# A change to a kernel

A Trainium2 kernel in Tile for eight cores. Each change is traced through the code before it is run; then its result is given, and at the end why.

## The inputs

From the reference program:

~~~python
kernel_name = 'mk_macaron_d2_jaxref_r8_be6ae6'
~~~

The reference program's inputs, by name, type and shape, before any split over the cores:

~~~text
L0_attn_x: bfloat16 [16, 512, 128]
L0_attn_WQ: bfloat16 [128, 128]
L0_attn_WK: bfloat16 [128, 128]
L0_attn_WV: bfloat16 [128, 128]
L0_ffn_Wg: bfloat16 [128, 8]
L0_ffn_bg: bfloat16 [8]
L0_ffn_W1: bfloat16 [8, 128, 512]
L0_ffn_b1: bfloat16 [8, 512]
L0_ffn_W2: bfloat16 [8, 512, 128]
L0_ffn_b2: bfloat16 [8, 128]
L1_attn_W_in: bfloat16 [512, 128]
L1_attn_conv_w1: bfloat16 [256, 4]
L1_attn_conv_b1: bfloat16 [256]
L1_attn_conv_w2: bfloat16 [256, 4]
L1_attn_conv_b2: bfloat16 [256]
L1_attn_conv_gates: bfloat16 [2]
L1_attn_W_x: bfloat16 [96, 256]
L1_attn_W_dt: bfloat16 [256, 64]
L1_attn_b_dt: bfloat16 [256]
L1_attn_A_log: bfloat16 [256, 16]
L1_attn_D_param: bfloat16 [256]
L1_attn_W_out: bfloat16 [128, 256]
L1_ffn_gate_w: bfloat16 [128, 8]
L1_ffn_w1: bfloat16 [8, 128, 512]
L1_ffn_b1: bfloat16 [8, 512]
L1_ffn_w2: bfloat16 [8, 512, 128]
L1_ffn_b2: bfloat16 [8, 128]
L1_ffn_gamma: bfloat16 [128]
L1_ffn_beta: bfloat16 [128]
~~~

## The kernel

This version passes the check below. Parts that the changes do not touch are left out, as marked.

~~~python
import concourse.bass as bass
import concourse.tile as tile
from concourse import mybir
from concourse.masks import make_identity
A = mybir.AluOpType
F = mybir.ActivationFunctionType
AX = mybir.AxisListType
BF = mybir.dt.bfloat16
FH = mybir.dt.float16
F32 = mybir.dt.float32
I32 = mybir.dt.int32
U32 = mybir.dt.uint32
CAP = 2458.0
EPS = 1e-5
NEG = -1.0e30
ALL = [list(range(8))]
def input_shard_spec():
    return {"L0_attn_x": (("core_a", "core_b", "hbm"), None, None)}
def kernel(tc, ins, outs):
    from contextlib import ExitStack
    nc = tc.nc
    V, S, G, PE, SP = nc.vector, nc.scalar, nc.gpsimd, nc.tensor, nc.sync
    out = outs[0]
    es = ExitStack()
    with es:
# ... lines 26 to 33 left out
        ygp = es.enter_context(tc.sbuf_pool(name="ygp", bufs=2))
        mm = es.enter_context(tc.psum_pool(name="mm", bufs=2))
        yp = es.enter_context(tc.psum_pool(name="yp", bufs=2))
        ap_ = es.enter_context(tc.psum_pool(name="ac", bufs=2))
        mp = es.enter_context(tc.psum_pool(name="mp", bufs=2))
        dram = es.enter_context(tc.tile_pool(name="dr", bufs=1, space=bass.MemoryType.DRAM))
        pid = V.partition_id()
        xin = ins["L0_attn_x"]
        xb = [w1p.tile([128, 4, 128], BF, name=f"xk0{h}") for h in range(2)]
        for h in range(2):
            SP.dma_start(out=xb[h][:], in_=xin[h, :, :].rearrange("(p j) d -> p j d", j=4))
        def load(name, shape, ap, dt=BF):
            t = cst.tile(shape, dt, name=name)
            SP.dma_start(out=t[:], in_=ap)
            return t
# ... lines 49 to 53 left out
        b2r = [None, None]
        def load_moe(i, pre, w1, b1, w2, b2):
            W1[i] = cst.tile([128, 8, 512], BF, name=f"W1_{i}")
            W2[i] = cst.tile([128, 8, 4, 128], BF, name=f"W2_{i}")
            b1b[i] = load(f"b1b{i}", [128, 8, 4], ins[b1][:, :].rearrange("e (p c) -> p e c", c=4))
            b2r[i] = cst.tile([32, 4, 128], BF, name=f"b2r{i}")
            G.memset(b2r[i][:], 0.0)
            for q in range(4):
                SP.dma_start(out=W1[i][:, 2 * q : 2 * q + 2, :], in_=ins[w1][2 * q : 2 * q + 2, :, :].rearrange("e d f -> d e f"))
                SP.dma_start(out=W2[i][:, 2 * q : 2 * q + 2, :, :], in_=ins[w2][2 * q : 2 * q + 2, :, :].rearrange("e (p c) d -> p e c d", c=4))
            for j in range(4):
                SP.dma_start(out=b2r[i][8 * j : 8 * j + 8, j, :], in_=ins[b2][:, :])
        load_moe(0, "L0", "L0_ffn_W1", "L0_ffn_b1", "L0_ffn_W2", "L0_ffn_b2")
        WQ = load("WQ", [128, 128], ins["L0_attn_WQ"][:, :])
        WK = load("WK", [128, 128], ins["L0_attn_WK"][:, :])
        WV = load("WV", [128, 128], ins["L0_attn_WV"][:, :])
# ... lines 70 to 83 left out
        idf = cst.tile([128, 128], F32, name="idf")
        make_identity(nc, idf[:])
        idb = cst.tile([128, 128], BF, name="idb")
        idh = cst.tile([128, 128], FH, name="idh")
        G.tensor_copy(out=idb[:], in_=idf[:])
        G.tensor_copy(out=idh[:], in_=idf[:])
        onesb = cst.tile([128, 128], BF, name="onesb")
        G.memset(onesb[:], 1.0)
        U = cst.tile([128, 128], BF, name="U")
        G.affine_select(out=U[:], in_=onesb[:], pattern=[[1, 128]], compare_op=A.is_gt, fill=0.0, base=0, channel_multiplier=-1)
        cmask = cst.tile([128, 128], BF, name="cmask")
        G.memset(cmask[:], 0.0)
        G.affine_select(out=cmask[:], in_=cmask[:], pattern=[[-1, 128]], compare_op=A.is_ge, fill=NEG, base=0, channel_multiplier=1)
        iota8 = cst.tile([128, 8], F32, name="iota8")
        G.iota(iota8[:], pattern=[[1, 8]], base=0, channel_multiplier=0, allow_small_or_imprecise_dtypes=True)
        rtab = cst.tile([128, 16], F32, name="rtab")
        G.memset(rtab[:, 0:8], 1.0)
        G.memset(rtab[:, 8:16], 0.0)
        rlt = cst.tile([128, 8], F32, name="rlt")
        V.tensor_copy(out=rlt[:], in_=rtab[:, bass.ds(8 - pid, 8)])
        def tof(src, shape, name):
            t = cst.tile(shape, F32, name=name)
            G.tensor_copy(out=t[:], in_=src[:])
            return t
# ... lines 108 to 112 left out
        x = [cst.tile([128, 4, 128], F32, name=f"x{h}") for h in range(2)]
        for h in range(2):
            G.tensor_copy(out=x[h][:], in_=xb[h][:])
        def rsqrt(v, n):
            y = wk.tile([128, n], F32, name="rs_y")
            t = wk.tile([128, n], F32, name="rs_t")
            V.tensor_scalar(out=y[:].bitcast(I32), in0=v[:].bitcast(I32), scalar1=1, scalar2=None, op0=A.arith_shift_right)
            V.tensor_scalar(out=y[:].bitcast(I32), in0=y[:].bitcast(I32), scalar1=-1.0, scalar2=float(0x5F3759DF), op0=A.mult, op1=A.add)
            for _ in range(2):
                V.scalar_tensor_tensor(out=t[:], in0=y[:], scalar=-0.5, in1=y[:], op0=A.mult, op1=A.mult)
                V.tensor_tensor(out=t[:], in0=t[:], in1=v[:], op=A.mult)
                V.scalar_tensor_tensor(out=y[:], in0=t[:], scalar=1.5, in1=y[:], op0=A.add, op1=A.mult)
            return y
        epsq = cst.tile([128, 2], F32, name="epsq")
        G.memset(epsq[:, 0:1], EPS)
        G.memset(epsq[:, 1:2], EPS * EPS)
        def ln(h, dt, double=False, act=False, src=None):
            src = x[h] if src is None else src
            st = wk.tile([128, 4, 6], F32, name="ln_st")
            mv = wk.tile([128, 4, 2], F32, name="ln_mv")
# ... lines 133 to 138 left out
            if act:
                r = wk.tile([128, n], F32, name="ln_ra")
                lv = wk.tile([128, n], F32, name="ln_lv")
# ... lines 142 to 145 left out
            else:
                ve = wk.tile([128, n], F32, name=f"ln_ve{n}")
# ... lines 148 to 152 left out
            xn = f2p.tile([128, 4, 128], F32, name="f2k") if dt == F32 else wk.tile([128, 4, 128], dt, name="xnh")
            for j in range(4):
                V.tensor_scalar(out=xn[:, j, :], in0=src[:, j, :], scalar1=mv[:, j, 0:1], scalar2=r[:, j : j + 1], op0=A.subtract, op1=A.mult)
            if double:
                ca = wk.tile([128, 4], F32, name="ln_ca")
                cbv = wk.tile([128, 4], F32, name="ln_cb")
# ... lines 159 to 165 left out
        def residual(h, res):
            ca, cbv = res
            for j in range(4):
                G.tensor_scalar(out=x[h][:, j, :], in0=x[h][:, j, :], scalar1=ca[:, j : j + 1], scalar2=cbv[:, j : j + 1], op0=A.mult, op1=A.add)
        def route(h, xf, i):
            ps = mp.tile([128, 4, 8], F32, name="mps")
            for j in range(4):
                PE.matmul(ps[:, j, :], lhsT=xf[:, j * 128 : (j + 1) * 128], rhs=Wg[i][:], start=True, stop=True)
            yield
            lg = wk.tile([128, 4, 8], F32, name="lg")
            if i == 0:
                V.tensor_tensor(out=lg[:], in0=ps[:], in1=bg0[:].unsqueeze(1).to_broadcast([128, 4, 8]), op=A.add)
            else:
                V.tensor_copy(out=lg[:], in_=ps[:])
            mx = wk.tile([128, 4, 8], F32, name="mx")
            mi = wk.tile([128, 4, 8], U32, name="mi")
            for j in range(4):
                V.max(out=mx[:, j, :], in_=lg[:, j, :])
                V.max_index(out=mi[:, j, :], in_max=mx[:, j, :], in_values=lg[:, j, :])
            yield
            idx = wk.tile([128, 4, 2], F32, name="idx")
            V.tensor_copy(out=idx[:], in_=mi[:, :, 0:2])
            oh = wk.tile([128, 4, 2, 8], BF, name=f"oh{h}")
            for k in range(2):
                V.tensor_tensor(out=oh[:, :, k, :], in0=iota8[:].unsqueeze(1).to_broadcast([128, 4, 8]), in1=idx[:, :, k : k + 1].to_broadcast([128, 4, 8]), op=A.is_equal)
            df = wk.tile([128, 4], F32, name=f"df{h}")
            V.tensor_tensor(out=df[:], in0=mx[:, :, 0], in1=mx[:, :, 1], op=A.subtract)
            yield
            return oh, df
        def halfgates(df):
            th = wk.tile([128, 4], F32, name="th")
            S.activation(th[:], df[:], F.Tanh, scale=0.5)
            g = wk.tile([128, 4, 2], F32, name="g")
            V.tensor_scalar(out=g[:, :, 0], in0=th[:], scalar1=0.25, scalar2=0.25, op0=A.mult, op1=A.add)
            V.tensor_scalar(out=g[:, :, 1], in0=th[:], scalar1=-0.25, scalar2=0.25, op0=A.mult, op1=A.add)
            return g
        def gates(oh, g, h):
            w = wk.tile([128, 4, 8], F32, name=f"w{h}")
            t = wk.tile([128, 4, 8], F32, name="wt")
            V.tensor_tensor(out=w[:], in0=oh[:, :, 0, :], in1=g[:, :, 0:1].to_broadcast([128, 4, 8]), op=A.mult)
            V.tensor_tensor(out=t[:], in0=oh[:, :, 1, :], in1=g[:, :, 1:2].to_broadcast([128, 4, 8]), op=A.mult)
            V.tensor_tensor(out=w[:], in0=w[:], in1=t[:], op=A.add)
            return w
        def gatesT(w, h):
            ps = mp.tile([32, 128], F32, name="mps")
            PE.transpose(ps[:], w[:].rearrange("p j e -> p (j e)"), idf[:])
            wT = wk.tile([32, 128], FH, name=f"wT{h}")
            V.tensor_copy(out=wT[:], in_=ps[:])
            return wT
        def capacity(ohs):
            cps = mp.tile([128, 16], F32, name="mps")
            n = 0
            for h in range(2):
                for j in range(4):
                    PE.matmul(cps[:], lhsT=onesb[:], rhs=ohs[h][:, j, :, :], start=(n == 0), stop=(n == 7))
                    n += 1
            mine = wk.tile([128, 16], F32, name="cmine")
            V.tensor_copy(out=mine[:], in_=cps[:])
            every = wk.tile([128, 8, 16], F32, name="cevery")
            with tc.collective(replica_groups=ALL, shared_outs=[every[:]], sems=1) as cc:
                (recv,) = cc.sems
                inc = cc.remote_dma_broadcast_einops(every[:], mine[:], remote_sem=recv, repeat="R p f -> S p R f")
                cc.wait_inc(recv, 16, acquire=[every[:]])
            pos = []
            for h in range(2):
                pps = mp.tile([128, 4, 16], F32, name="mps")
                seq = []
                for jj in range(4):
                    seq.append((pps[:], U, ohs[h][:, jj, :, :].rearrange("p k e -> p (k e)").unsqueeze(1).to_broadcast([128, 4, 16])))
                if h == 1:
                    for jj in range(4):
                        seq.append((pps[:], onesb, ohs[0][:, jj, :, :].rearrange("p k e -> p (k e)").unsqueeze(1).to_broadcast([128, 4, 16])))
                for jj in range(3):
                    seq.append((pps[:, jj + 1 :, :], idb, ohs[h][:, jj, :, :].rearrange("p k e -> p (k e)").unsqueeze(1).to_broadcast([128, 3 - jj, 16])))
                for q, (o, l, r) in enumerate(seq):
                    PE.matmul(o, lhsT=l[:], rhs=r, start=(q == 0), stop=(q == len(seq) - 1), skip_group_check=True)
                ph = wk.tile([128, 4, 16], F32, name=f"pos{h}")
                V.tensor_copy(out=ph[:], in_=pps[:])
                pos.append(ph)
            em = wk.tile([128, 8, 16], F32, name="em")
            V.tensor_tensor(out=em[:], in0=every[:], in1=rlt[:].unsqueeze(2).to_broadcast([128, 8, 16]), op=A.mult)
            base = wk.tile([128, 16], F32, name="base")
            V.reduce_sum(out=base[:], in_=em[:].rearrange("p r k -> p k r"), axis=AX.X)
            tot = wk.tile([128, 8], F32, name="tot")
            V.reduce_sum(out=tot[:], in_=every[:, :, 0:8].rearrange("p r k -> p k r"), axis=AX.X)
            V.tensor_tensor(out=base[:, 8:16], in0=base[:, 8:16], in1=tot[:], op=A.add)
            thr = wk.tile([128, 16], F32, name="thr")
            V.tensor_scalar(out=thr[:], in0=base[:], scalar1=-1.0, scalar2=CAP, op0=A.mult, op1=A.add)
            res = []
            for h in range(2):
                kp = wk.tile([128, 4, 16], F32, name="kp")
                V.tensor_tensor(out=kp[:], in0=pos[h][:], in1=thr[:].unsqueeze(1).to_broadcast([128, 4, 16]), op=A.is_lt)
                o2 = wk.tile([128, 4, 2, 8], F32, name=f"ohk{h}")
                V.tensor_tensor(out=o2[:].rearrange("p j k e -> p j (k e)"), in0=kp[:], in1=ohs[h][:].rearrange("p j k e -> p j (k e)"), op=A.mult)
                res.append(o2)
            return res
        class Moe:
            def __init__(self, i, h, pool=True, wide=0, yact=False):
                self.yact = yact
                self.i, self.h, self.pool, self.wide = i, h, pool, wide
                self.out = None
                self.hT = {}
                self.acc = self.pend = self.ypend = None
                self.w = None
                self.done1 = self.done2 = 0
            def prep(self, act=False, lnact=False, src=None):
                h, i = self.h, self.i
                self.xT = wk.tile([128, 512], FH, name=f"xT{h}")
                xn, res = yield from ln(h, F32, double=(i == 1), act=lnact, src=src)
                ps = mp.tile([128, 512], F32, name="mps")
                for j in range(4):
                    PE.transpose(ps[:, j * 128 : (j + 1) * 128], xn[:, j, :], idf[:])
                yield
                self.xf = xf = f2p.tile([128, 512], F32, name="f2k")
                if act:
                    if i == 1:
                        S.activation(self.xT[:], ps[:], F.Identity, scale=gaf[:, 0:1], bias=bef[:, 0:1])
                    else:
                        S.copy(self.xT[:], ps[:])
                if i == 1:
                    V.tensor_scalar(out=xf[:], in0=ps[:], scalar1=gaf[:, 0:1], scalar2=bef[:, 0:1], op0=A.mult, op1=A.add)
                else:
                    V.tensor_copy(out=xf[:], in_=ps[:])
                if not act:
                    G.tensor_copy(out=self.xT[:], in_=xf[:])
                if res is not None:
                    residual(h, res)
                yield
            def route(self):
                self.oh, self.df = yield from route(self.h, self.xf, self.i)
            def th(self):
                self.g = halfgates(self.df)
            def gate(self, oh=None):
                self.w = gates(self.oh if oh is None else oh, self.g, self.h)
            def mm1(self, e, c0, c1):
                i = self.i
                if c0 == 0:
                    if self.wide == 2:
                        t = w1p.tile([128, 4, 512], FH, name=f"{'BC'[e // 4]}b{e % 4}")
                        self.hT[e] = [t[:, 0:2, :], t[:, 2:4, :]]
                    elif self.wide == 1 and e >= 6:
                        self.hT[e] = [dap.tile([128, 2, 512], FH, name="dA")[:] for _ in range(2)]
                    else:
                        t = htp.tile([128, 4, 512], FH, name="hT")
                        self.hT[e] = [t[:, 0:2, :], t[:, 2:4, :]]
                hT = self.hT[e]
                for c in range(c0, c1):
                    ps = mm.tile([128, 512], F32, name="mm1")
                    PE.matmul(ps[:], lhsT=W1[i][:, e, c::4], rhs=self.xT[:], start=True, stop=True)
                    S.activation(hT[c // 2][:, c % 2, :], ps[:], F.Gelu if i == 1 else F.Gelu_apprx_tanh, bias=b1[i][:, e, c : c + 1])
            def mm2(self, e, j0, j1):
                i, h = self.i, self.h
                hT = self.hT[e]
                if j0 == 0:
                    self.y = yp.tile([128, 4, 128], F32, name="y")
                y = self.y
                for j in range(j0, j1):
                    for c in range(4):
                        PE.matmul(y[:, j, :], lhsT=hT[c // 2][:, c % 2, j * 128 : (j + 1) * 128], rhs=W2[i][:, e, c, :], start=(c == 0), stop=(c == 3))
                if j1 == 4:
                    del self.hT[e]
                    self.ypend = (e, y)
            def gate_y(self):
                if self.ypend and self.w is not None:
                    e, y = self.ypend
                    self.ypend = None
                    yg = ygp.tile([128, 4, 128], FH, name="yg")
                    if self.yact:
                        for j in range(4):
                            S.activation(yg[:, j, :], y[:, j, :], F.Copy, scale=self.w[:, j, e : e + 1])
                    else:
                        V.tensor_tensor(out=yg[:], in0=y[:], in1=self.w[:, :, e : e + 1].to_broadcast([128, 4, 128]), op=A.mult)
                    self.pend = (e, yg)
                    if e == (5 if self.pool else 1):
                        self.wT = gatesT(self.w, self.h)
            def flush(self):
                if self.pend:
                    e, yg = self.pend
                    self.pend = None
                    first = 6 if self.pool else 2
                    if e < first:
                        self.last = G.tensor_tensor(out=x[self.h][:], in0=x[self.h][:], in1=yg[:], op=A.add)
                        return
                    if e == first:
                        self.acc = ap_.tile([128, 4, 128], F32, name="acc")
                        PE.matmul(self.acc[:], lhsT=self.wT[:], rhs=b2r[self.i][:], start=True, stop=False, skip_group_check=True)
                    PE.matmul(self.acc[:], lhsT=idh[:], rhs=yg[:], start=False, stop=(e == 7), skip_group_check=True)
            def finish(self):
                self.gate_y()
                self.flush()
                if self.out is None:
                    V.tensor_tensor(out=x[self.h][:], in0=x[self.h][:], in1=self.acc[:], op=A.add)
                else:
                    for u in range(2):
                        V.tensor_tensor(out=self.out[u][:].rearrange("p (j d) -> p j d", j=2), in0=x[self.h][:, 2 * u : 2 * u + 2, :], in1=self.acc[:, 2 * u : 2 * u + 2, :], op=A.add)
        fifo = []
        cur = [None]
        def half1(m):
            e, k = m.done1 // 2, m.done1 % 2
            m.mm1(e, 2 * k, 2 * k + 2)
            m.done1 += 1
            fifo.append((m, e, k))
        def pick(m, pri, early):
            cand = fifo if cur[0] is None else [t for t in fifo if t[0] is cur[0]]
            if cur[0] is None and pri is not None:
                cand = [t for t in fifo if t[0] is pri] + [t for t in fifo if t[0] is not pri]
            for t in cand:
                q, e, k = t
                if (q.w is None and not early) or q.done1 < 2 * e + 2 or (q is m and q.done1 == 2 * e + 2):
                    if pri is None:
                        return None
                    continue
                fifo.remove(t)
                cur[0] = q if k == 0 else None
                return t
            return None
        def tick(m=None, side=None, n=1, fast=False, lagj=0, pri=None, early=False):
            first, second = [], []
            if m is not None and m.done1 < 16:
                e, k = m.done1 // 2, m.done1 % 2
                first = [(e, 2 * k), (e, 2 * k + 1)]
                m.done1 += 1
            for _ in range(2 if (len(fifo) > 4 or m is None or fast) else 1):
                t = pick(m, pri, early)
                if t is None:
                    break
                second += [(t[0], t[1], 2 * t[2]), (t[0], t[1], 2 * t[2] + 1)]
            if first:
                fifo.append((m, first[0][0], first[0][1] // 2))
            per = (len(second) + 1) // 2 if first else len(second)
            for u in range(2):
                if first:
                    m.mm1(first[u][0], first[u][1], first[u][1] + 1)
                for q, e, j in second[u * per : (u + 1) * per]:
                    q.mm2(e, j, j + 1)
                    if j == lagj:
                        q.gate_y()
                    if j == lagj + 1:
                        q.flush()
                    if j == 3 and e == 7:
                        q.finish()
            if side is not None:
                for _ in range(n):
                    next(side, None)
        def drain(m, side=None, n=1):
            while any(q is m for q, _, _ in fifo):
                tick(None, side, n)
        C, vaug, pT = {}, [], []
        def setup_attn():
            mps_ = mp.tile([128, 128], F32, name="mps")
            PE.matmul(mps_[:], lhsT=WQ[:], rhs=WK[:], start=True, stop=True)
            Mqk = C['Mqk'] = cst.tile([128, 128], FH, name="Mqk")
            V.tensor_copy(out=Mqk[:], in_=mps_[:])
            wtp = mp.tile([128, 128], BF, name="mps")
            PE.transpose(wtp[:], WV[:], idb[:])
            WVT = C['WVT'] = cst.tile([128, 128], BF, name="WVT")
            V.tensor_copy(out=WVT[:], in_=wtp[:])
            vaug[:] = [cst.tile([128, 4, 130], FH, name="vaug")] * 2
            pT[:] = [cst.tile([128, 4, 512], FH, name="pT")] * 2
            G.memset(vaug[0][:], 1.0)
            G.memset(pT[0][:], 0.0)
        def xT_nat(h, name, act=False):
            xn, _ = yield from ln(h, FH)
            ps = mp.tile([128, 512], FH, name="mps")
            for j in range(4):
                PE.transpose(ps[:, j * 128 : (j + 1) * 128], xn[:, j, :], idh[:])
            yield
            xT = wk.tile([128, 512], FH, name=name)
# ... lines 434 to 439 left out
        def attn_a(h, st):
            xT = yield from xT_nat(h, "xTn")
            qps = mp.tile([128, 512], F32, name="mps")
            PE.matmul(qps[:], lhsT=C["Mqk"][:], rhs=xT[:], start=True, stop=True)
            qT = hp.tile([128, 512], FH, name="hs")
            V.tensor_scalar(out=qT[:], in0=qps[:], scalar1=float(128.0**-0.5), scalar2=None, op0=A.mult)
            yield
            nm = wk.tile([128, 4], F32, name="snm")
            m4 = wk.tile([128, 4], F32, name="sm")
            st["ss"], st["nm"] = [], nm
            for i in range(4):
                n = (i + 1) * 128
                sp_ = mp.tile([128, 512], F32, name="mps")
                PE.matmul(sp_[:, 0:n], lhsT=qT[:, i * 128 : n], rhs=xT[:, 0:n], start=True, stop=False, skip_group_check=True)
                PE.matmul(sp_[:, i * 128 : n], lhsT=idb[:], rhs=cmask[:], start=False, stop=True, skip_group_check=True)
                z = hp.tile([128, 512], BF, name="db")
                V.tensor_scalar(out=z[:, 0:n], in0=sp_[:, 0:n], scalar1=0.0, scalar2=NEG, op0=A.is_equal, op1=A.mult)
                s = f2p.tile([128, 512], F32, name="f2k")
# ... lines 458 to 461 left out
            vps = mp.tile([128, 4, 128], F32, name="mps")
# ... lines 463 to 466 left out
        def attn_b(h, st):
            ps = []
            for i in range(4):
                n = (i + 1) * 128
                p = dap.tile([128, 512], FH, name="dA")
# ... lines 472 to 474 left out
            for i in range(4):
                n = (i + 1) * 128
                p = ps[i]
                tp = mp.tile([128, 4, 128], FH, name="mps")
# ... lines 479 to 482 left out
            for jj in range(2):
                ops = mp.tile([128, 2, 130], F32, name="mps")
# ... lines 485 to 488 left out
                ri = wk.tile([128, 2], F32, name="ri")
# ... lines 490 to 494 left out
        def setup_mamba():
# ... lines 496 to 500 left out
            dg = cst.tile([128, 2, 2, 4, 128], BF, name="dg")
# ... lines 502 to 505 left out
            dD = cst.tile([128, 2, 128], BF, name="dD")
# ... lines 507 to 509 left out
            WinT = cst.tile([128, 4, 128], BF, name="WinT")
            tp = mp.tile([128, 4, 128], BF, name="mps")
# ... lines 512 to 514 left out
            WxT = cst.tile([128, 2, 96], BF, name="WxT")
            tp = mp.tile([128, 2, 96], BF, name="mps")
# ... lines 517 to 519 left out
            WdtT = cst.tile([64, 2, 128], BF, name="WdtT")
            tp = mp.tile([64, 2, 128], BF, name="mps")
# ... lines 522 to 524 left out
            WoT = cst.tile([128, 2, 128], BF, name="WoT")
            tp = mp.tile([128, 2, 128], BF, name="mps")
# ... lines 527 to 530 left out
            An = cst.tile([128, 2, 16], F32, name="An")
# ... lines 532 to 534 left out
            gm = cst.tile([128, 2], F32, name="gm")
            gmx = cst.tile([128, 1], F32, name="gmx")
# ... lines 537 to 539 left out
            gs = cst.tile([128, 1], F32, name="gs")
# ... lines 541 to 544 left out
            r["xpad"] = [[cst.tile([128, 518], FH, name=f"xpad{h}{c}") for c in range(2)] for h in range(2)]
# ... lines 546 to 549 left out
        bcd = [dram.tile([32, 512], FH, name=f"bcd{h}") for h in range(2)]
        def evac(act, o, i):
            if act:
                S.copy(o, i)
            else:
                V.tensor_copy(out=o, in_=i)
        def mamba_1(h, r, m, act=False):
            m["xT"] = yield from xT_nat(h, "xTn", act)
            yield
            for c in range(2):
                ps = mp.tile([128, 512], F32, name="mps")
                PE.matmul(ps[:], lhsT=r["WinT"][:, c, :], rhs=m["xT"][:], start=True, stop=True)
                evac(act, r["xpad"][h][c][:, 6:518], ps[:])
                yield
        def mamba_2(h, r, m):
            m["xc"], m["zs"], m["xk"] = [], [], []
            for c in range(2):
                xk = []
                for k in range(2):
                    ps = mp.tile([128, 512], F32, name="mps")
                    for j in range(4):
                        o = 6 - (3 - j) * (k + 1)
                        PE.matmul(ps[:], lhsT=r["dg"][:, k, c, j, :], rhs=r["xpad"][h][c][:, o : o + 512], start=(j == 0), stop=(j == 3))
                    t = w1p.tile([128, 512], FH, name=f"xk{k}{c}")
                    S.activation(t[:], ps[:], F.Silu, bias=r["cbf"][k][:, c : c + 1])
                    xk.append(t)
                m["xk"].append(xk)
            for c in range(2):
                ps = mp.tile([128, 512], F32, name="mps")
                PE.matmul(ps[:], lhsT=r["WinT"][:, 2 + c, :], rhs=m["xT"][:], start=True, stop=True)
                z = wk.tile([128, 512], FH, name=f"zs{c}")
                S.activation(z[:], ps[:], F.Silu)
                m["zs"].append(z)
        def mamba_3(h, r, m, act=False):
            for c in range(2):
                xk = m["xk"][c]
                xcc = wk.tile([128, 512], FH, name=f"xc{c}")
                V.tensor_scalar(out=xcc[:], in0=xk[0][:], scalar1=r["gm"][:, 0:1], scalar2=None, op0=A.mult)
                V.scalar_tensor_tensor(out=xcc[:], in0=xk[1][:], scalar=r["gm"][:, 1:2], in1=xcc[:], op0=A.mult, op1=A.add)
                m["xc"].append(xcc)
                yield
            ps = mp.tile([96, 512], F32, name="mps")
            for c in range(2):
                PE.matmul(ps[:], lhsT=r["WxT"][:, c, :], rhs=m["xc"][c][:], start=(c == 0), stop=(c == 1))
            bc = w1p.tile([96, 512], FH, name="bc")
            evac(act, bc[64:96, :], ps[64:96, :])
            SP.dma_start(out=bcd[h][:], in_=bc[64:96, :])
            evac(act, bc[0:64, :], ps[0:64, :])
            m["dtl"] = bc[0:64, :]
            yield
            m["Bb"] = [w1p.tile([128, 4, 512], FH, name=f"Bb{q}") for q in range(4)]
            m["Cb"] = [w1p.tile([128, 4, 512], FH, name=f"Cb{q}") for q in range(4)]
            for q in range(4):
                SP.dma_start(out=m["Bb"][q][:], in_=bcd[h][4 * q : 4 * q + 4, :].partition_broadcast(128))
                SP.dma_start(out=m["Cb"][q][:], in_=bcd[h][16 + 4 * q : 20 + 4 * q, :].partition_broadcast(128))
            yield
        def mamba_4(h, r, m):
            m["dls"], m["dxs"], m["yz"] = [], [], []
            for c in range(2):
                ps = mp.tile([128, 512], F32, name="mps")
                PE.matmul(ps[:], lhsT=r["WdtT"][:, c, :], rhs=m["dtl"], start=True, stop=True)
                dl = wk.tile([128, 512], F32, name=f"dl{c}")
                S.activation(dl[:], ps[:], F.Softplus, bias=r["bdtf"][:, c : c + 1])
                dx = wk.tile([128, 512], BF, name=f"dx{c}")
                G.tensor_tensor(out=dx[:], in0=dl[:], in1=m["xc"][c][:], op=A.mult)
                m["dls"].append(dl)
                m["dxs"].append(dx)
        def scan_a(r, m, q):
            c, n = q // 8, (q % 8) * 2
            dA = dap.tile([128, 2, 512], BF, name="dA")
            for q2 in range(2):
                S.activation(dA[:, q2, :], m["dls"][c][:], F.Exp, scale=r["An"][:, c, n + q2 : n + q2 + 1])
            m.setdefault("dA", {})[q] = dA
        late = []
        def scan_late():
            while late:
                late.pop(0)()
        def scan_b(r, m, q, direct=False):
            c, n = q // 8, (q % 8) * 2
            if n == 0:
                m[f"yps{c}"] = ap_.tile([128, 512], F32, name="acc")
                PE.matmul(m[f"yps{c}"][:], lhsT=r["dD"][:, c, :], rhs=m["xc"][c][:], start=True, stop=False)
            yps = m[f"yps{c}"]
            dA = m["dA"].pop(q)
            db = hp.tile([128, 2, 512], BF, name="db")
            if direct:
                for q2 in range(2):
                    ps = mp.tile([128, 512], F32, name="mps")
                    for c2 in range(2):
                        PE.matmul(ps[:], lhsT=r["WxT"][:, c2, 64 + n + q2 : 65 + n + q2].to_broadcast([128, 128]), rhs=m["xc"][c2][:], start=(c2 == 0), stop=(c2 == 1))
                    V.tensor_tensor(out=db[:, q2, :], in0=ps[:], in1=m["dxs"][c][:], op=A.mult)
            else:
                G.tensor_tensor(out=db[:], in0=m["dxs"][c][:].unsqueeze(1).to_broadcast([128, 2, 512]), in1=m["Bb"][n // 4][:, n % 4 : n % 4 + 2, :], op=A.mult)
            hs = hp.tile([128, 2, 512], BF, name="hs")
            for q2 in range(2):
                V.tensor_tensor_scan(out=hs[:, q2, :], data0=dA[:, q2, :], data1=db[:, q2, :], initial=0.0, op0=A.mult, op1=A.add)
                if q2 == 0:
                    scan_late()
            def cmul():
                hc = hcp.tile([128, 2, 512], BF, name="hc")
                (G if q % 3 == 1 else V).tensor_tensor(out=hc[:], in0=hs[:], in1=m["Cb"][n // 4][:, n % 4 : n % 4 + 2, :], op=A.mult)
                for q2 in range(2):
                    PE.matmul(yps[:], lhsT=idb[:], rhs=hc[:, q2, :], start=False, stop=(n + q2 == 15))
            late.append(cmul)
        def scan_end(m, c):
            t = w1p.tile([128, 512], BF, name=f"yz{c}")
            V.tensor_tensor(out=t[:], in0=m[f"yps{c}"][:], in1=m["zs"][c][:], op=A.mult)
            m["yz"].append(t)
        def mamba_b(h, r, m):
            ops = mp.tile([128, 4, 128], F32, name="mps")
            for j in range(4):
                for c in range(2):
                    PE.matmul(ops[:, j, :], lhsT=m["yz"][c][:, j::4], rhs=r["WoT"][:, c, :], start=(c == 0), stop=(c == 1))
            V.tensor_tensor(out=x[h][:], in0=ops[:], in1=x[h][:], op=A.add)
        def send(m, last):
            h = m.h
            for u in range(2):
                if last:
                    every = w1p.tile([128, 8, 256], BF, name=f"Bb{u}")
                else:
                    every = htp.tile([128, 8, 256], BF, name="hT")
                with tc.collective(replica_groups=ALL, shared_outs=[every[:]], sems=1) as cc:
                    (recv,) = cc.sems
                    cc.remote_dma_broadcast_einops(every[:], m.out[u][:], remote_sem=recv, repeat="R p f -> S p R f")
                    cc.wait_inc(recv, 16, acquire=[every[:]])
                SP.dma_start(
                    out=out[:, :, :].rearrange("(r b) (p j) d -> b p r j d", b=2, j=4)[h, :, :, 2 * u : 2 * u + 2, :].rearrange("p r j d -> p r (j d)"),
                    in_=every[:],
                )
        def run(*gens):
            gens = list(gens)
            while gens:
                for g in list(gens):
                    if next(g, gens) is gens:
                        gens.remove(g)
        def chain(*gens):
            for g in gens:
                yield from g
        def attention(h, st):
            yield from attn_a(h, st)
        warm = cst.tile([128, 1], F32, name="warm")
        V.memset(warm[:], 0.0)
        ACT, PEE, DVE = mybir.EngineType.Activation, mybir.EngineType.PE, mybir.EngineType.DVE
        A0, A1 = Moe(0, 0), Moe(0, 1)
        B0, B1 = Moe(0, 0, wide=2), Moe(0, 1, wide=1)
        C0, C1 = Moe(1, 0), Moe(1, 1, pool=False)
        D0, D1 = Moe(1, 0, pool=False, yact=True), Moe(1, 1)
        for m in (D0, D1):
            m.out = [wk.tile([128, 256], BF, name=f"omine{u}") for u in range(2)]
        with tc.manual_schedule(engines={ACT}):
            with tc.manual_schedule(engines={PEE}):
                S.activation(warm[:], warm[:], F.Gelu_apprx_tanh)
                run(A0.prep(act=True, src=xb[0]), A1.prep(act=True, src=xb[1]))
                p = chain(A0.route(), A1.route())
                for _ in range(3):
                    tick(A0, p, 3)
                run(p)
                A0.th()
                A1.th()
                ohk = capacity([A0.oh, A1.oh])
                for _ in range(5):
                    half1(A0)
                A0.gate(ohk[0])
                A1.gate(ohk[1])
                while A0.done1 < 16:
                    tick(A0, fast=True)
                while any(q is A0 for q, _, _ in fifo):
                    tick(None)
                    tick(A1, fast=True)
            if True:
                setup_attn()
                st = {}
                p = attn_a(0, st)
                for _ in range(9):
                    tick(A1, p, 1)
                run(p)
                p = chain(attn_b(0, st), B0.prep(act=True))
                next(p)
                while A1.done1 < 16:
                    tick(A1, p, 2, fast=True)
                run(p)
                drain(A1)
                st1 = {}
                p = chain(attn_a(1, st1), B0.route())
                for _ in range(11):
                    tick(B0, p, 1)
                run(p)
                with tc.issue_after(A1.last.ins if hasattr(A1.last, 'ins') else A1.last):
                    r = setup_mamba()
                p = attn_b(1, st1)
                next(p)
                while B0.done1 < 16:
                    tick(B0, p, 2)
                run(p)
            with tc.manual_schedule(engines={PEE}):
                run(chain(B1.prep(act=True), B1.route()))
                B0.th()
                B1.th()
                half1(B1)
                ohk = capacity([B0.oh, B1.oh])
                half1(B1)
                half1(B1)
                B0.gate(ohk[0])
                B1.gate(ohk[1])
                n = 0
                while any(q is B0 for q, _, _ in fifo):
                    tick(B1 if n % 2 else None, pri=B0)
                    n += 1
                p = chain(C0.prep(act=True), C0.route())
                while B1.done1 < 16:
                    tick(B1, p, 1)
                for _ in range(6):
                    next(p, None)
                tick(C0, p, 2, pri=C0)
                tick(C0, p, 2, pri=C0)
                run(p)
                C0.th()
                C0.gate()
                p = chain(C1.prep(), C1.route())
                while C0.done1 < 16:
                    tick(C0, None if any(q is B1 for q, _, _ in fifo) else p, 1, pri=C0)
                while any(q is B1 for q, _, _ in fifo):
                    tick(None, pri=B1)
                run(p)
                C1.th()
                C1.gate()
                while any(q is C0 for q, _, _ in fifo):
                    tick(C1, pri=C0)
            if True:
                m0, m1 = {}, {}
                p = mamba_1(0, r, m0)
                while C1.done1 < 16:
                    tick(C1, p, 1)
                run(p)
                mamba_2(0, r, m0)
                drain(C1)
                run(mamba_3(0, r, m0), mamba_1(1, r, m1))
                mamba_4(0, r, m0)
                for q in range(4):
                    scan_a(r, m0, q)
                mamba_2(1, r, m1)
            with tc.manual_schedule(engines={DVE}):
                for q in range(3):
                    scan_a(r, m0, q + 4)
                    scan_b(r, m0, q, direct=(q < 2))
                p = mamba_3(1, r, m1, True)
                scan_b(r, m0, 3)
                next(p)
                scan_b(r, m0, 4)
                next(p)
                scan_a(r, m0, 7)
                run(p)
                scan_a(r, m0, 8)
                scan_a(r, m0, 9)
                mamba_4(1, r, m1)
                scan_b(r, m0, 5)
                scan_b(r, m0, 6)
                scan_a(r, m0, 10)
                scan_b(r, m0, 7)
                scan_a(r, m0, 11)
                scan_b(r, m0, 8)
                scan_end(m0, 0)
                for q in range(9, 16):
                    if q + 3 < 16:
                        scan_a(r, m0, q + 3)
                    else:
                        scan_a(r, m1, q - 13)
                    scan_b(r, m0, q)
                scan_a(r, m1, 3)
                scan_b(r, m1, 0)
                scan_end(m0, 1)
                scan_a(r, m1, 4)
                scan_b(r, m1, 1)
                mamba_b(0, r, m0)
                scan_a(r, m1, 5)
                scan_a(r, m1, 6)
                p = chain(D0.prep(act=True), D0.route())
                next(p), next(p), next(p), next(p)
                scan_b(r, m1, 2)
                scan_a(r, m1, 7)
                next(p), next(p)
                scan_a(r, m1, 8)
                scan_b(r, m1, 3)
                next(p)
                scan_a(r, m1, 9)
                scan_b(r, m1, 4)
                next(p)
                tick(D0)
                tick(D0)
                scan_b(r, m1, 5)
                run(p)
                tick(D0)
                D0.th()
                tick(D0)
                scan_b(r, m1, 6)
                D0.gate()
                tick(D0, lagj=2)
                tick(D0, lagj=2)
                scan_b(r, m1, 7)
                tick(D0, lagj=2)
                tick(D0, lagj=2)
                scan_b(r, m1, 8)
                scan_end(m1, 0)
                scan_a(r, m1, 10)
                scan_a(r, m1, 11)
                scan_a(r, m1, 12)
                scan_b(r, m1, 9)
                for q in range(10, 13):
                    tick(D0, lagj=2)
                    tick(D0, lagj=2)
                    scan_b(r, m1, q)
                scan_a(r, m1, 13)
                scan_a(r, m1, 14)
                scan_a(r, m1, 15)
                scan_b(r, m1, 13)
                while D0.done1 < 16:
                    tick(D0, lagj=2)
                scan_b(r, m1, 14)
                while any(q is D0 for q, _, _ in fifo):
                    if len(fifo) <= 2 and late:
                        scan_b(r, m1, 15)
                        scan_late()
                        scan_end(m1, 1)
                        mamba_b(1, r, m1)
                    tick(None, lagj=2)
                send(D0, False)
                run(D1.prep(act=True))
                p = D1.route()
                for _ in range(4):
                    tick(D1, p, 1)
                run(p)
                D1.th()
                D1.gate()
                while D1.done1 < 16:
                    tick(D1, fast=True)
                drain(D1)
                send(D1, True)
~~~

## The check

Each version is built for the chip and then run in the instruction-level simulator with its race detector on. The run must end, and the outputs must be finite and agree with the reference within bounds. A version can fail by a data race, a semaphore race, a deadlock, NaN or inf, wrong values, a read of memory that it has not written, or a refusal by the build. The simulator fills memory that was never written with NaN and refuses most reads of bytes that still belong to an earlier tile. Tile gives a tile its slot at its first write; tiles of one tag take their slots in the order in which the code first writes them, while other ready work may be reordered; a deadlock over slots is found when the kernel is built.

## Change 1, to the kernel above

~~~diff
--- before.py
+++ after.py
@@ -265,7 +265,8 @@
                 self.i, self.h, self.pool, self.wide = i, h, pool, wide
                 self.out = None
                 self.hT = {}
-                self.acc = self.pend = self.ypend = None
+                self.acc = None
+                self.pend, self.ypend = [], []
                 self.w = None
                 self.done1 = self.done2 = 0
             def prep(self, act=False, lnact=False, src=None):
@@ -317,39 +318,39 @@
                 i, h = self.i, self.h
                 hT = self.hT[e]
                 if j0 == 0:
-                    self.y = yp.tile([128, 4, 128], F32, name="y")
+                    if self.w is None and len(self.ypend) >= 2:
+                        self.y = ap_.tile([128, 4, 128], F32, name="acc")
+                    else:
+                        self.y = yp.tile([128, 4, 128], F32, name="y")
                 y = self.y
                 for j in range(j0, j1):
                     for c in range(4):
                         PE.matmul(y[:, j, :], lhsT=hT[c // 2][:, c % 2, j * 128 : (j + 1) * 128], rhs=W2[i][:, e, c, :], start=(c == 0), stop=(c == 3))
                 if j1 == 4:
                     del self.hT[e]
-                    self.ypend = (e, y)
+                    self.ypend.append((e, y))
             def gate_y(self):
-                if self.ypend and self.w is not None:
-                    e, y = self.ypend
-                    self.ypend = None
+                while self.ypend and self.w is not None:
+                    e, y = self.ypend.pop(0)
                     yg = ygp.tile([128, 4, 128], FH, name="yg")
-                    if self.yact:
-                        for j in range(4):
-                            S.activation(yg[:, j, :], y[:, j, :], F.Copy, scale=self.w[:, j, e : e + 1])
-                    else:
-                        V.tensor_tensor(out=yg[:], in0=y[:], in1=self.w[:, :, e : e + 1].to_broadcast([128, 4, 128]), op=A.mult)
-                    self.pend = (e, yg)
-                    if e == (5 if self.pool else 1):
+                    V.tensor_tensor(out=yg[:], in0=y[:], in1=self.w[:, :, e : e + 1].to_broadcast([128, 4, 128]), op=A.mult)
+                    self.pend.append((e, yg))
+                    if e == (5 if self.pool else 2):
                         self.wT = gatesT(self.w, self.h)
+                    if self.ypend:
+                        self.flush()
             def flush(self):
-                if self.pend:
-                    e, yg = self.pend
-                    self.pend = None
-                    first = 6 if self.pool else 2
+                while self.pend:
+                    e, yg = self.pend.pop(0)
+                    first = 6 if self.pool else 0
                     if e < first:
                         self.last = G.tensor_tensor(out=x[self.h][:], in0=x[self.h][:], in1=yg[:], op=A.add)
-                        return
+                        continue
                     if e == first:
                         self.acc = ap_.tile([128, 4, 128], F32, name="acc")
-                        PE.matmul(self.acc[:], lhsT=self.wT[:], rhs=b2r[self.i][:], start=True, stop=False, skip_group_check=True)
-                    PE.matmul(self.acc[:], lhsT=idh[:], rhs=yg[:], start=False, stop=(e == 7), skip_group_check=True)
+                    PE.matmul(self.acc[:], lhsT=idh[:], rhs=yg[:], start=(e == first), stop=(e == 7), skip_group_check=True)
+                    if e == 6:
+                        PE.matmul(self.acc[:], lhsT=self.wT[:], rhs=b2r[self.i][:], start=False, stop=False, skip_group_check=True)
             def finish(self):
                 self.gate_y()
                 self.flush()
@@ -634,7 +635,7 @@
             db = hp.tile([128, 2, 512], BF, name="db")
             if direct:
                 for q2 in range(2):
-                    ps = mp.tile([128, 512], F32, name="mps")
+                    ps = mm.tile([128, 512], F32, name="mm1")
                     for c2 in range(2):
                         PE.matmul(ps[:], lhsT=r["WxT"][:, c2, 64 + n + q2 : 65 + n + q2].to_broadcast([128, 128]), rhs=m["xc"][c2][:], start=(c2 == 0), stop=(c2 == 1))
                     V.tensor_tensor(out=db[:, q2, :], in0=ps[:], in1=m["dxs"][c][:], op=A.mult)
@@ -691,9 +692,9 @@
         V.memset(warm[:], 0.0)
         ACT, PEE, DVE = mybir.EngineType.Activation, mybir.EngineType.PE, mybir.EngineType.DVE
         A0, A1 = Moe(0, 0), Moe(0, 1)
-        B0, B1 = Moe(0, 0, wide=2), Moe(0, 1, wide=1)
+        B0, B1 = Moe(0, 0, pool=False, wide=2), Moe(0, 1, wide=1)
         C0, C1 = Moe(1, 0), Moe(1, 1, pool=False)
-        D0, D1 = Moe(1, 0, pool=False, yact=True), Moe(1, 1)
+        D0, D1 = Moe(1, 0, pool=False), Moe(1, 1)
         for m in (D0, D1):
             m.out = [wk.tile([128, 256], BF, name=f"omine{u}") for u in range(2)]
         with tc.manual_schedule(engines={ACT}):
@@ -707,10 +708,14 @@
                 A0.th()
                 A1.th()
                 ohk = capacity([A0.oh, A1.oh])
-                for _ in range(5):
-                    half1(A0)
+                for _ in range(2):
+                    tick(A0, early=True)
+                for _ in range(2):
+                    tick(A0, early=True, fast=True)
                 A0.gate(ohk[0])
                 A1.gate(ohk[1])
+                A0.gate_y()
+                A0.flush()
                 while A0.done1 < 16:
                     tick(A0, fast=True)
                 while any(q is A0 for q, _, _ in fifo):
@@ -743,14 +748,22 @@
                 run(p)
             with tc.manual_schedule(engines={PEE}):
                 run(chain(B1.prep(act=True), B1.route()))
+                half1(B1)
                 B0.th()
                 B1.th()
+                for _ in range(2):
+                    tick(None, early=True, pri=B0)
+                ohk = capacity([B0.oh, B1.oh])
                 half1(B1)
-                ohk = capacity([B0.oh, B1.oh])
+                tick(None, early=True, pri=B0)
+                half1(B1)
+                tick(None, early=True, pri=B0)
                 half1(B1)
                 half1(B1)
                 B0.gate(ohk[0])
                 B1.gate(ohk[1])
+                B0.gate_y()
+                B0.flush()
                 n = 0
                 while any(q is B0 for q, _, _ in fifo):
                     tick(B1 if n % 2 else None, pri=B0)
@@ -783,96 +796,86 @@
                 run(p)
                 mamba_2(0, r, m0)
                 drain(C1)
-                run(mamba_3(0, r, m0), mamba_1(1, r, m1))
+                run(mamba_3(0, r, m0))
                 mamba_4(0, r, m0)
-                for q in range(4):
-                    scan_a(r, m0, q)
+                ne = [0]
+                def exps(upto):
+                    while ne[0] <= min(upto, 31):
+                        scan_a(r, (m0, m1)[ne[0] // 16], ne[0] % 16)
+                        ne[0] += 1
+                def step(g, **kw):
+                    scan_b(r, (m0, m1)[g // 16], g % 16, **kw)
+                run(mamba_1(1, r, m1))
+                exps(3)
                 mamba_2(1, r, m1)
             with tc.manual_schedule(engines={DVE}):
-                for q in range(3):
-                    scan_a(r, m0, q + 4)
-                    scan_b(r, m0, q, direct=(q < 2))
+                exps(6)
+                step(0, direct=True)
+                exps(7)
+                step(1, direct=True)
+                exps(8)
+                step(2)
                 p = mamba_3(1, r, m1, True)
-                scan_b(r, m0, 3)
                 next(p)
-                scan_b(r, m0, 4)
+                exps(9)
+                step(3)
                 next(p)
-                scan_a(r, m0, 7)
-                run(p)
-                scan_a(r, m0, 8)
-                scan_a(r, m0, 9)
+                step(4)
+                run(p)
+                exps(11)
+                step(5)
+                step(6)
                 mamba_4(1, r, m1)
-                scan_b(r, m0, 5)
-                scan_b(r, m0, 6)
-                scan_a(r, m0, 10)
-                scan_b(r, m0, 7)
-                scan_a(r, m0, 11)
-                scan_b(r, m0, 8)
-                scan_end(m0, 0)
-                for q in range(9, 16):
-                    if q + 3 < 16:
-                        scan_a(r, m0, q + 3)
-                    else:
-                        scan_a(r, m1, q - 13)
-                    scan_b(r, m0, q)
-                scan_a(r, m1, 3)
-                scan_b(r, m1, 0)
+                for g in range(7, 17):
+                    exps(g + 7)
+                    step(g)
+                    if g == 8:
+                        scan_end(m0, 0)
                 scan_end(m0, 1)
-                scan_a(r, m1, 4)
-                scan_b(r, m1, 1)
+                exps(24)
+                step(17)
                 mamba_b(0, r, m0)
-                scan_a(r, m1, 5)
-                scan_a(r, m1, 6)
+                exps(25)
                 p = chain(D0.prep(act=True), D0.route())
                 next(p), next(p), next(p), next(p)
-                scan_b(r, m1, 2)
-                scan_a(r, m1, 7)
+                step(18)
                 next(p), next(p)
-                scan_a(r, m1, 8)
-                scan_b(r, m1, 3)
-                next(p)
-                scan_a(r, m1, 9)
-                scan_b(r, m1, 4)
+                exps(26)
+                step(19)
                 next(p)
                 tick(D0)
                 tick(D0)
-                scan_b(r, m1, 5)
+                step(20)
                 run(p)
                 tick(D0)
                 D0.th()
                 tick(D0)
-                scan_b(r, m1, 6)
+                tick(D0)
+                step(21)
                 D0.gate()
-                tick(D0, lagj=2)
-                tick(D0, lagj=2)
-                scan_b(r, m1, 7)
-                tick(D0, lagj=2)
-                tick(D0, lagj=2)
-                scan_b(r, m1, 8)
-                scan_end(m1, 0)
-                scan_a(r, m1, 10)
-                scan_a(r, m1, 11)
-                scan_a(r, m1, 12)
-                scan_b(r, m1, 9)
-                for q in range(10, 13):
+                for g in range(22, 26):
                     tick(D0, lagj=2)
                     tick(D0, lagj=2)
-                    scan_b(r, m1, q)
-                scan_a(r, m1, 13)
-                scan_a(r, m1, 14)
-                scan_a(r, m1, 15)
-                scan_b(r, m1, 13)
+                    tick(D0, lagj=2) if D0.done1 < 16 else None
+                    step(g)
+                    if g == 24:
+                        scan_end(m1, 0)
                 while D0.done1 < 16:
                     tick(D0, lagj=2)
-                scan_b(r, m1, 14)
+                exps(31)
+                g = 26
                 while any(q is D0 for q, _, _ in fifo):
-                    if len(fifo) <= 2 and late:
-                        scan_b(r, m1, 15)
-                        scan_late()
-                        scan_end(m1, 1)
-                        mamba_b(1, r, m1)
+                    if g < 31:
+                        step(g)
+                        g += 1
                     tick(None, lagj=2)
+                while g < 32:
+                    step(g)
+                    g += 1
                 send(D0, False)
+                scan_late()
+                scan_end(m1, 1)
+                mamba_b(1, r, m1)
                 run(D1.prep(act=True))
                 p = D1.route()
                 for _ in range(4):
~~~

### Trace

1. The diff, hunk by hunk.
- `__init__`: `pend` and `ypend` become lists.
- `mm2`: with `self.w is None` and two or more y's pending, y comes from `ap_` tag "acc" instead of `yp` tag "y".
- `gate_y`/`flush`: loops over the lists. The `yact` path is gone. For `pool=False`, `wT` is made at e == 2 and `first` is 0. The bias matmul moves to e == 6.
- `scan_b`: direct PSUM goes from `mp` to `mm`.
- B0 becomes `pool=False`; D0 loses `yact`.
- A section: five `half1` become four early ticks, then gate and flush.
- B section: four early ticks of B0 around `capacity`, five `half1(B1)`, then gates, `B0.gate_y()` and `B0.flush()`.
- Scan section: `exps`/`step` re-order the exponentials and scans. B1's final scan tail moves after `send(D0, False)`.

2. PSUM space. `mm`, `yp`, `ap_` and `mp` have `bufs=2` each. Every [128, 512] F32 tile is 2048 bytes, one bank, so the four pools take all 8 banks. The change adds no pool or tag, so space is unchanged. It does add users of tag "acc", which has two slots.

3. Accumulation order. Is the bias still added once, to a started group? At e == first the matmul uses `start=True` over all 512 columns. Later ones use `start=False`; e == 6 adds `wT` times `b2r`, and e == 7 stops. With `pool=True`, first is 6, so the yg matmul opens the group and the bias follows. The Trainium skill's PSUM page says a matmul without `first_mm` adds where the bit is set, and the first matmul set all those columns. `wT` is written at gate e = 5 or e = 2, before the e == 6 flush. The arithmetic closes.

4. A section. How many y's are pending before the gate?
- Tick 1: `done1` = 1, fifo empty, (0,0) appended.
- Tick 2: `done1` = 2; `pick` sees `q is m and q.done1 == 2 * e + 2` and returns None; (0,1) appended.
- Tick 3, fast: `done1` = 3; (0,0) and (0,1) are taken, j = 0..3 run, and y for e = 0 goes to `yp`. `ypend` has length 1.
- Tick 4: `done1` = 4; e = 1 is refused by the same equality.

After `A0.gate`, `gate_y` pops e = 0 and `flush` adds it to x on GpSimd from an SBUF `yg`. One `yp` slot and one `yg` slot are used, so this part closes.

5. B section, fifo state. B0's 16 halves were pushed with `w` None and `early` False, so `pick` returned None each time and all 16 entries remain. `cur[0]` is None after `drain(A1)`. `half1(B1)` adds (B1,0,0). Then `tick(None, early=True, pri=B0)` makes two picks, because m is None:
- Tick 1: (B0,0,0) and (B0,0,1), `done1` = 16, accepted. y0: `len(ypend)` = 0, so a `yp` slot.
- Tick 2: e = 1. `len` = 1, so the second `yp` slot.
- Tick 3, after `capacity` and a `half1`: e = 2. `len` = 2 and `w` None, so `ap_` "acc" slot 0.
- Tick 4: e = 3. `len` = 3, so "acc" slot 1.

In all of these `gate_y` does nothing, since `self.w` is None. Four y's are pending, and both "acc" slots belong to y2 and y3.

6. Is there an "acc" slot left when B0's real accumulator is first written? `B0.gate(ohk[0])` sets w and `B0.gate_y()` runs its loop:
- e = 0: yg0 takes one `ygp` slot, `V.tensor_tensor` reads y0, `pend` = [(0, yg0)]. `ypend` still holds three, so `self.flush()` runs.
- `flush`: `pool=False` gives `first = 0`, so e < first fails and e == first holds. `self.acc = ap_.tile(..., name="acc")` follows, then `PE.matmul(self.acc[:], lhsT=idh[:], rhs=yg[:], start=True...)`.

This is the third tile of tag "acc" in that stretch, after y2 and y3. Its first write needs y2 or y3 to be released.

7. Could y2 be released without that matmul? Its last reader is the Vector multiply for e = 2, emitted two loop trips later. If only program order lay between, Vector could run it independently. It writes yg2, however, and `ygp` has `bufs=2` with the single tag "yg". yg0 and yg1 hold both slots, tiles of a tag being first written in code order. yg2 therefore needs yg0 or yg1 released. yg0's reader is the blocked `PE.matmul` into acc. yg1's reader is the next matmul into the same acc. The y3 release needs yg3, which sits behind yg2.

8. The cycle in full: acc's first write waits for y2's slot; y2's release waits for the multiply into yg2; yg2 waits for yg0's slot; yg0's release waits for acc's first write. No reordering on Vector breaks it, and PE is moreover under `manual_schedule(engines={PEE})` there. No earlier occupant of "acc" matters, since y2 and y3 alone fill both slots.

9. Remaining places.
- B1's halves: five plus two interleaved ticks make 7, as three plus four did before, so its "hT" demand at that point does not grow.
- `self.last` is read only from A1, which stays `pool=True`.
- Direct `ps` in `mm` is an ordinary one-bank tile, read by one Vector operation with its other input in SBUF.
- `exps(g + 7)` before `step(g)` keeps up to eight dA tiles live. The `bufs` of `dap` is in omitted lines, so nothing is concluded there.
- The final scan tail precedes `D1.prep`, so x[1] is complete when read.

10. Weighing. The slot cycle in B0's gating is certain on every schedule and is met while the kernel is built, before any value could go wrong. The forecast is a deadlock over the "acc" and "yg" slots.

Verdict before the run: it deadlocks (chance of passing: 4 in 100).

### Result

The version deadlocked.

~~~text
concourse.bass_interp.DeadlockException: Deadlock detected!
Tile acc_1769 (needed by I-1770, InstMatmult from kernel.py::351) is waiting for a slot of tag 'acc' (without tag= or offset=, a tile's tag is its name) of pool 'ac' (bufs=2); all of that tag's slots are held by acc_1703, acc_1727.
Tile yg_1774 (needed by I-1775, InstTensorTensor from kernel.py::336) is waiting for a slot of tag 'yg' (without tag= or offset=, a tile's tag is its name) of pool 'ygp' (bufs=2); all of that tag's slots are held by yg_1767, yg_1771.
If the tiles on a line above must be live at the same time, raise bufs= for their tag or give some of them another tag.
Core 0, ins I-1773, InstMatmult from kernel.py::351 deadlocked waiting for instruction I-1770, InstMatmult from kernel.py::351 to start in instruction I-1773
Core 0, ins I-1777, InstMatmult from kernel.py::211 deadlocked waiting for instruction I-1773, InstMatmult from kernel.py::351 to start in instruction I-1777
Core 0, ins I-1779, InstTensorCopy from kernel.py::213 deadlocked waiting for instruction I-1777, InstMatmult from kernel.py::211 to complete in instruction I-1779
Core 0, ins I-1780, InstMatmult from kernel.py::351 deadlocked waiting for instruction I-1775, InstTensorTensor from kernel.py::336 to complete in instruction I-1780
Core 0, ins I-1780, InstMatmult from kernel.py::351 deadlocked waiting for instruction I-1777, InstMatmult from kernel.py::211 to start in instruction I-1780
Core 0, ins I-1780, InstMatmult from kernel.py::351 deadlocked waiting for instruction I-1773, InstMatmult from kernel.py::351 to start in instruction I-1780
Core 0, ins I-1782, InstTensorTensor from kernel.py::336 deadlocked waiting for instruction I-1775, InstTensorTensor from kernel.py::336 to start in instruction I-1782
Core 0, ins I-1783, InstMatmult from kernel.py::351 deadlocked waiting for instruction I-1782, InstTensorTensor from kernel.py::336 to complete in instruction I-1783
[cut]
~~~

## Trying a fix

Steps 6 to 8 found it: acc_1703 and acc_1727 are y2 and y3; acc_1769 is B0's accumulator; yg_1774 awaits yg_1767 or yg_1771. Banks are full and `yg` has only two slots, so one acc slot must stay free: the fourth early B0 tick goes. The A section's early ticks use no acc.

~~~diff
--- before.py
+++ after.py
@@ -758,5 +758,4 @@
                 tick(None, early=True, pri=B0)
                 half1(B1)
-                tick(None, early=True, pri=B0)
                 half1(B1)
                 half1(B1)
~~~

Only y2 borrows acc, so B0's accumulator opens in the other slot and yg0 is released. B0 drains in five ticks, two with B1, so B1 still reaches 7 halves. The remaining risk is the scan section: D0.acc and yps0 fill acc when step(24) wants yps1, which must wait for scan_end(m1, 0). PE is not manual there, so no cycle is expected. The left-out bufs of dap weigh too. Chance of passing: 77 in 100.

The patched version passed the check.

The run confirms that one less early B0 tick removes the cycle and that no later slot deadlock follows, `step(24)` included; the patched version was not run on a chip. The patch cures the fault and gives up y3 before the gates. The try's "The A section's early ticks use no acc" is false: y2 of A0 takes one slot. The `len(self.ypend) >= 2` branch in `mm2` still sets no limit, so parking y3 of B0 again would bring the cycle back.

## Why change 1 failed

The rule is that a tile needs a free slot at its first write, so parked y's that are released only after the accumulator opens must fit with it in the two slots of "acc". The two `yg` slots, held by yg0 and yg1, keep y2 from being gated before the accumulator opens. For `pool=False` the change sets `first` to 0, so the accumulator opens with the first gated y and only one y may be parked in "acc".

Before the change, every y came from `yp`, and `q.w is None and not early` refused B0's halves until its gates were there.

On a chip. The build stops while the instructions are being ordered, so no program exists and nothing reaches a chip.

On a chip. The build stops while the instructions are being ordered, so no program exists and nothing reaches a chip.

The trace in hindsight. The forecast was right. Steps 5 to 8 decided it, and their counts hold; the message names the same tags and holders.

Step 4 counts from a wrong start. The three calls `tick(A0, p, 3)` had already brought `done1` to 3 and left three halves in `fifo`. The four early ticks therefore bring `done1` to 7 and finish y0, y1 and y2, so `ypend` has length 3 and y2 takes an "acc" slot. The step's use of one `yp` slot and one `yg` slot is therefore false too: both `yp` slots are taken, and three yg's pass through the two `yg` slots. That this part closes still holds: A0 has `pool=True`, so `flush` adds these yg's to x on GpSimd and needs no accumulator before e = 6.

Step 1 misnames the moved scan tail, which belongs to `m1` and not to B1.

Step 9's total of 7 B1 halves holds once B0 is drained: the kernel before the change makes four B1 ticks in that loop, the failing version would make two. The `dap` doubt rests on a left-out `bufs`; the deadlock does not settle it, though the patched version passed with those lines untouched.

To carry over. When a change parks early results in another tag's slots, count every later user of that tag, including the accumulator whose matmuls must run before the parked tiles can be released, and follow the release through any other small tag on the way.
